# A change to a kernel

A Trainium2 kernel in raw Bass. Each change is traced through the code before it is run; then its result is given, and at the end why.

## The inputs

The reference program's inputs, by name, type and shape:

~~~text
x: float32 [64, 128, 256]
adj: int32 [64, 128, 128]
L0_gnn_ln1_g: float32 [256]
L0_gnn_ln1_b: float32 [256]
L0_gnn_ln2_g: float32 [256]
L0_gnn_ln2_b: float32 [256]
L0_gnn_wq: float32 [256, 256]
L0_gnn_bq: float32 [256]
L0_gnn_wk: float32 [256, 256]
L0_gnn_bk: float32 [256]
L0_gnn_wv: float32 [256, 256]
L0_gnn_bv: float32 [256]
L0_gnn_wo: float32 [256, 256]
L0_gnn_bo: float32 [256]
L0_gnn_w1: float32 [256, 1024]
L0_gnn_b1: float32 [1024]
L0_gnn_w2: float32 [1024, 256]
L0_gnn_b2: float32 [256]
L1_gnn_Wq: float32 [256, 256]
L1_gnn_Wk: float32 [256, 256]
L1_gnn_Wv: float32 [256, 256]
L1_gnn_Wo: float32 [256, 256]
L1_gnn_bo: float32 [256]
L1_gnn_gamma: float32 [256]
L1_gnn_beta: float32 [256]
~~~

## The kernel

This version passes the check below. Parts that the changes do not touch are left out, as marked.

~~~python
import concourse.bass as bass
from concourse import mybir
from contextlib import ExitStack
GRAPHS, NODES, D = 64, 128, 256
HEADS = 8
HD = D // HEADS
HIDDEN = 4 * D
PER = 4
GROUPS = GRAPHS // PER + 1
TOK = PER * NODES
# ... lines 11 to 21 stand in the diff
def pairs(g):
    return range(size(g) // 2)
def graph0(g):
    return 0 if isinstance(g, int) and g == 0 else PER * g - 2
def pair0(g):
    return 0 if isinstance(g, int) and g == 0 else 2 * g - 1
def ln0(g):
    return 0 if isinstance(g, int) and g == 0 else 13 * g - 6
def ln_end(g):
    return ln0(g) + 3 * size(g) + 1
def toks(g):
    return slice(0, NODES * size(g))
def of_pair(q):
    return slice(2 * q, 2 * q + 2)
def build(nc, x, adj, ln1_g, ln1_b, ln2_g, ln2_b, wq, bq, wk, bk, wv, bv, wo, bo, w1, b1, w2, b2,
# ... lines 37 to 39 left out
    def group_of(t, inner, g):
        if isinstance(g, int) and g == 0:
            return t[0:2].rearrange(f"b {inner} -> n b {inner[-1]}")
        if isinstance(g, int) and g == GROUPS - 1:
            return t[GRAPHS - 2:GRAPHS].rearrange(f"b {inner} -> n b {inner[-1]}")
        return t[2:GRAPHS - 2].rearrange(f"(g b) {inner} -> g n b {inner[-1]}", b=PER)[g - 1]
    with ExitStack() as ctx:
        def sb(name, shape, dt=f32):
            return ctx.enter_context(nc.sbuf_tensor(name, shape, dt))
        def sem(name):
            return ctx.enter_context(nc.semaphore(name))
# ... lines 51 to 56 left out
        qk1_p = parts("qk1", [128, KT, D])
        vo1_p = parts("vo1", [128, KT, D])
# ... lines 59 to 64 left out
        cols = {n: vec_cols[:, first_col[n]:first_col[n] + k] for n, _, k in vectors}
        ln1_gs = sb("ln1_gs", [128, KT])
        rows = {n: sb(n + "_r", [128, D]) for n in ("bo", "b2", "bo1", "gamma", "beta")}
        ident = sb("ident", [128, 128])
        minus_half = sb("minus_half", [128, PER])
        probe = sb("probe", [128, 1])
        xs = sb("xs", [128, PER, D])
# ... lines 72 to 78 left out
        x_bo = sb("x_bo", [128, PER, D])
        nx = sb("nx", [128, PER, D])
# ... lines 81 to 90 left out
        x1 = sb("x1", [128, PER, D])
        x1_b2 = sb("x1_b2", [128, PER, D])
        n2T = parts("n2T", [128, KT, TOK])
        hT = parts("hT", [128, HT, TOK])
        x2 = sb("x2", [128, PER, D])
# ... lines 96 to 108 left out
            return flat(t).rearrange("p (t n) -> p t n", t=KT)
        raw = {"wk": x1[:, 0:KT, :], "wq": x1[:, KT:2 * KT, :], "wv": square(pen1[:, :, :]),
               "wq1": x2[:, 0:KT, :], "wk1": x2[:, KT:2 * KT, :],
# ... lines 112 to 118 stand in the diff
        bank = [ctx.enter_context(nc.psum_tensor(f"bank{i}", [128, 512], f32)) for i in range(8)]
        av_bank, wo_bank = 0, 1
        up_bank = (4, 5, 6, 7)
        down_bank = (4, 5)
# ... lines 123 to 138 stand in the diff
        pe_s, pe_pT, pe_av, pe_wo = sem("pe_s"), sem("pe_pT"), sem("pe_av"), sem("pe_wo")
        pe_n2T = sem("pe_n2T")
# ... lines 141 to 145 left out
        act_k, act_q, act_v = sem("act_k"), sem("act_q"), sem("act_v")
        act_p, act_pT = sem("act_p"), sem("act_pT")
        act_n2T = sem("act_n2T")
# ... lines 149 to 152 left out
        ln_dve = {n: sem(f"ln{n}_dve") for n in (1, 2, 3)}
        dve_nxT = sem("dve_nxT")
        dve_s, dve_r, dve_p = sem("dve_s"), sem("dve_r"), sem("dve_p")
        dve_pT, dve_attn, dve_x1 = sem("dve_pT"), sem("dve_attn"), sem("dve_x1")
        dve_n2T = sem("dve_n2T")
        dve_h = sem("dve_h")
        dve_x2 = sem("dve_x2")
# ... lines 160 to 165 left out
        pool_adj, pool_pen0, pool_edge = sem("pool_adj"), sem("pool_pen0"), sem("pool_edge")
        pool_bias = sem("pool_bias")
# ... lines 168 to 182 stand in the diff
                sp.wait_ge(pool_bias, g)
                sp.dma_start(adj_i[:, 0:size(g), :], group_of(adj, "n k", g)).then_inc(adj_load, 16)
            def load_weight(n, dst, src):
                sp.dma_start(dst, src.rearrange("(t p) n -> p t n", p=128)).then_inc(w_load[n], 16)
# ... lines 187 to 208 stand in the diff
            store(0)
            with sp.Fori(4, GROUPS - 1) as g:
                load_adj(g)
# ... lines 212 to 217 left out
            for b, finished, count in ((0, pool_out, 2 * GROUPS), (1, dve_out, 2)):
                sp.wait_ge(finished, count)
                sp.dma_start(out[GRAPHS - 2 + b], y[:, b, :]).then_inc(out_store, 16)
            sp.wait_ge(out_store, 16 * (GROUPS + 1))
        @block.tensor
        def _(pe):
            mm, tr = nc.tensor.matmul, nc.tensor.transpose
# ... lines 225 to 231 left out
            def nodes(b):
                return slice(128 * b, 128 * b + 128)
# ... lines 234 to 239 left out
            def shift_columns(dst, w, b, cols_out):
                for m in range(cols_out):
                    for t in range(KT):
                        last = mm(dst[:, m:m + 1], w(t, m), b[:, t:t + 1], start=(t == 0), stop=(t == KT - 1))
                return last
            def shifts_kq():
# ... lines 246 to 250 left out
                last.then_inc(pe_shift, 1)
            def shift_v():
                pe.wait_ge(w_load["wv"], 16)
                shift_columns(bank[3][:, 0:KT], lambda t, m: raw["wv"][:, t, nodes(m)],
                              cols["ln1_b"], KT).then_inc(pe_shift, 1)
            def shift_bo():
                pe.wait_ge(dve_shift, 6)
                pe.wait_ge(act_q, 2)
                pe.wait_ge(w_load["wo"], 16)
                for t in range(KT):
                    last = mm(bank[4][:, 0:D], bv_cols[:, t, :], wo_f[:, t, :], start=(t == 0), stop=(t == KT - 1))
# ... lines 262 to 294 stand in the diff
                    last = mm3(bank[k_bank[m]][:, toks(g)], both(wk_p, ALL, t, nodes(m)), both(nxT, ALL, t, toks(g)),
                               t == 0, t == KT - 1)
                last.then_inc(pe_k, 1)
            def project_q(g, m, B=False):
                if m == 0:
                    pe.wait_ge(act_k, 2 * g + 1)
# ... lines 301 to 306 left out
            def project_v(g, q):
                if q == 0:
                    pe.wait_ge(dve_nxT, 2 * g + 2)
                for b in (2 * q, 2 * q + 1):
                    for t in range(KT):
                        last = mm3(bank[v_bank[q]][:, row(b)], both(nxT, ALL, t, nodes(b)), both(wv_p, ALL, t),
                                   t == 0, t == KT - 1)
                last.then_inc(pe_v, 1)
            def scores(g, q):
                if q == 0:
# ... lines 317 to 322 stand in the diff
                        part = slice(HD * r, HD * r + HD)
                        last = mm(bank[r][:, nodes(place)], qT[part, t, nodes(b)], kT[part, t, nodes(b)],
                                  start=True, stop=True, tile_position=(HD * r, 0))
                last.then_inc(pe_s, 1)
            def p_transpose(g, q):
                for r in range(HPT):
                    pe.wait_ge(dve_p, 4 * (pair0(g) + q) + r + 1)
                    for place in range(4):
                        last = tr(bank[r][:, nodes(place)], p_s[:, r, place, :], ident[:, :])
                    last.then_inc(pe_pT, 1)
            def attend(g, q):
# ... lines 334 to 342 left out
            def out_project(g, q):
                pe.wait_ge(dve_attn, pair0(g) + q + 1)
                for b in range(2):
                    for t in range(KT):
                        last = mm(bank[wo_bank][:, row(b)], avT[:, 2 * b + t, :], wo_f[:, t, :],
                                  start=(t == 0), stop=(t == KT - 1))
                last.then_inc(pe_wo, 1)
            def n2_transpose(g, P, B):
                if P:
                    pe.wait_ge(act_k, 2 * g + 4)
                if B:
                    pe.wait_ge(act_t, g)
# ... lines 355 to 361 stand in the diff
                    pe.wait_ge(dve_n2T, 2 * g + 2)
                    pe.wait_ge(act_p1T, g)
                elif j == 1 and A:
                    pe.wait_ge(act_v, pair0(g + 1) + size(g + 1) // 2)
                elif j == 2:
                    pe.wait_ge(dve_y, graph0(g) - 2 if not isinstance(g, int) or g > 1 else graph0(g))
                elif j == 3:
                    pe.wait_ge(dve_y, graph0(g))
                elif j >= 4:
                    pe.wait_ge(dve_h, HT * g + j - 3)
# ... lines 372 to 421 left out
            def attend1(g):
# ... lines 423 to 426 left out
                for q in pairs(g):
                    for b in (2 * q, 2 * q + 1):
                        last = mm(bank[av1_bank[q]][:, row(b)], p1T[:, b, :], vo[:, b, :], start=True, stop=True)
                    last.then_inc(pe_av1, 1)
# ... lines 431 to 459 stand in the diff
                    mlp_up(gb, 6, A)
                    mlp_up(gb, 7, A)
                if A2:
# ... lines 463 to 473 stand in the diff
                if A2:
                    p_transpose(ga, 1)
# ... lines 476 to 502 left out
                if P and size(gp) > 2:
                    if B:
                        pe.wait_ge(dve_s1, gb + 1)
# ... lines 506 to 528 stand in the diff
                turn(g + 1, g, g - 1)
            turn(GROUPS - 1, GROUPS - 2, GROUPS - 3)
            turn(None, GROUPS - 1, GROUPS - 2)
            turn(None, None, GROUPS - 1)
        @block.scalar
        def _(act):
            run = nc.scalar.activation
            for n, src, k in vectors:
                act.dma_start(vec_rows[first_col[n]:first_col[n] + k, :], src.rearrange("(t p) -> t p", p=128)).then_inc(vec_load, 16)
            def identity(dst, src, **kw):
                return run(dst, src, ACT.Identity, **kw)
            def high(n, w, gain=None):
                act.wait_ge(w_load[n], 16)
                for t in range(KT):
                    last = run(w[0][:, t, :], raw[n][:, t, :], ACT.Copy, scale=gain[:, t:t + 1])
                last.then_inc(act_hi, 1)
            def high_w1():
                act.wait_ge(w_load["w1"], 32)
# ... lines 547 to 552 stand in the diff
                    last = run(w2_p[0][:, 4 * i:4 * i + 4, :], w2_raw[i], ACT.Copy)
                last.then_inc(act_hi, 1)
# ... lines 555 to 561 stand in the diff
                    act.wait_ge(pe_nxT, 2 * g + t + 1)
                    identity(nxT[0][:, t, toks(g)], bank[nx_bank[t]][:, toks(g)]).then_inc(act_nxT, 1)
            def k_copy(g, t):
                act.wait_ge(pe_k, 2 * g + t + 1)
                if t == 0:
                    act.wait_ge(pe_s, pair0(g))
                run(kT[:, t, toks(g)], bank[k_bank[t]][:, toks(g)], ACT.Identity, bias=cols["bk"][:, t:t + 1]).then_inc(act_k, 1)
            def q_copy(g, t):
                act.wait_ge(pe_q, 2 * g + t + 1)
                run(qT[:, t, toks(g)], bank[q_bank[t]][:, toks(g)], ACT.Identity, bias=cols["bq"][:, t:t + 1]).then_inc(act_q, 1)
            def v_copy(g, q):
                act.wait_ge(pe_v, pair0(g) + q + 1)
                act.wait_ge(pe_av, pair0(g) - 1 if q == 0 and not (isinstance(g, int) and g < 2) else pair0(g))
                identity(v[:, of_pair(q), :, :],
                         bank[v_bank[q]][:, :].rearrange("p (b h d) -> p b h d", b=2, h=HEADS)).then_inc(act_v, 1)
            def exps(g, q, r):
                act.wait_ge(dve_s, 4 * (pair0(g) + q) + r + 1)
                for place in range(4):
                    last = run(bank[r][:, NODES * place:NODES * place + NODES], p_s[:, r, place, :], ACT.Exp, scale=-1.0,
                               bias=neg_max[:, r, place:place + 1], accum_out=psum[:, r, place:place + 1])
                last.then_inc(act_p, 1)
            def pT_copy(g, q, r):
                act.wait_ge(pe_pT, 4 * (pair0(g) + q) + r + 1)
                run(pT[:, r, :, :], bank[r][:, :].rearrange("p (h n) -> p h n", h=4), ACT.Identity).then_inc(act_pT, 1)
# ... lines 586 to 592 stand in the diff
                run(h, h, ACT.Gelu, bias=cols["b1"][:, j:j + 1]).then_inc(act_h, 1)
                act.wait_ge(act_h, HT * g + j + 1)
                act.wait_ge(pe_down, pair0(g))
                identity(hT[0][:, j, toks(g)], h).then_inc(act_h_hi, 1)
            def x2T_copy(g):
                for t in range(KT):
                    act.wait_ge(pe_x2T, 2 * g + t + 1)
                    identity(x2T_f[:, t, toks(g)], bank[x2_bank[t]][:, toks(g)]).then_inc(act_x2T, 1)
# ... lines 601 to 620 left out
            def turn(gp, ga, gb):
                P, A, B = gp is not None, ga is not None, gb is not None
# ... lines 623 to 627 left out
                if A:
                    pT_copy(ga, 0, 0)
                    pT_copy(ga, 0, 2)
                if B:
# ... lines 632 to 642 stand in the diff
                if P:
                    nxT_copy(gp)
# ... lines 645 to 657 left out
                if P:
                    q_copy(gp, 0)
                if A:
# ... lines 661 to 668 stand in the diff
                    exps(gp, 0, 0)
                if B:
# ... lines 671 to 680 left out
            act.wait_ge(dve_cols, 1)
            high("wk", wk_p, cols["ln1_g"])
            act.wait_ge(dve_shift, 1)
# ... lines 684 to 686 left out
            act.wait_ge(dve_shift, 4)
            k_copy(0, 0)
            k_copy(0, 1)
            q_copy(0, 0)
            q_copy(0, 1)
# ... lines 692 to 698 stand in the diff
                turn(g + 1, g, g - 1)
            turn(GROUPS - 1, GROUPS - 2, GROUPS - 3)
            turn(None, GROUPS - 1, GROUPS - 2)
            turn(None, None, GROUPS - 1)
        @block.vector
        def _(dve):
            V = nc.vector
            V.memset(minus_half[:, :], -0.5).then_inc(dve_half, 1)
            def low(dst, src, hi, gain=None):
                if gain is None:
                    return V.tensor_tensor(dst, src, hi.bitcast(f32), ALU.subtract)
                return V.scalar_tensor_tensor(out=dst, in0=src, scalar=gain, in1=hi.bitcast(f32),
                                              op0=ALU.mult, op1=ALU.subtract)
            def shifts_kq():
                dve.wait_ge(pe_shift, 1)
                V.tensor_tensor(cols["bk"], bank[2][:, 0:KT], cols["bk"], ALU.add).then_inc(dve_shift, 1)
                V.tensor_tensor(cols["bq"], bank[2][:, KT:2 * KT], cols["bq"], ALU.add).then_inc(dve_shift, 1)
                dve.wait_ge(dve_shift, 3)
                V.tensor_scalar(cols["bq"], cols["bq"], SCALE0, None, ALU.mult).then_inc(dve_shift, 1)
            def shift_v():
# ... lines 719 to 754 stand in the diff
                    V.bn_stats(lns[n]["stats"][:, b, :], src[:, b, :]).then_inc(ln_dve[n], 1)
            def moments(n, g):
                t, s, k = lns[n], ln_dve[n], size(g)
                dve.wait_ge(s, ln0(g) + k)
                dve.sem_inc(stand_dve, 1)
                for b in range(k):
                    V.bn_aggr(t["mv"][:, b, :], t["stats"][:, b, :]).then_inc(s, 1)
                dve.wait_ge(s, ln0(g) + 2 * k)
                dve.wait_ge(ln_pool[n], g)
                V.tensor_scalar(t["ve"][:, 0:k], t["mv"][:, 0:k, 1], EPS, None, ALU.add).then_inc(s, 1)
            def normed(n, g, src, dst):
                t, s = lns[n], ln_dve[n]
                dve.wait_ge(ln_pool[n], g + 1)
                dve.sem_inc(stand_dve, 1)
# ... lines 769 to 781 stand in the diff
                    low(nxT[1][:, t, toks(g)], bank[nx_bank[t]][:, toks(g)], nxT[0][:, t, toks(g)]).then_inc(dve_nxT, 1)
            def biased(g, q, r):
                dve.wait_ge(pe_s, pair0(g) + q + 1)
# ... lines 785 to 792 left out
            def divided(g, q, r):
                count = 4 * (pair0(g) + q) + r + 1
                dve.wait_ge(act_p, count)
                V.reciprocal(rsum[:, r, :], psum[:, r, :]).then_inc(dve_r, 1)
                dve.wait_ge(dve_r, count)
                V.tensor_tensor(p_s[:, r, :, :], bank[r][:, :].rearrange("p (h n) -> p h n", h=4),
                                rsum[:, r, :, None].to_broadcast([128, 4, NODES]), ALU.mult).then_inc(dve_p, 1)
            def pT_copy(g, q, r):
                dve.wait_ge(pe_pT, 4 * (pair0(g) + q) + r + 1)
                V.tensor_copy(pT[:, r, :, :], bank[r][:, :].rearrange("p (h n) -> p h n", h=4)).then_inc(dve_pT, 1)
            def attn_copy(g, q):
                dve.wait_ge(pe_av, pair0(g) + q + 1)
                V.tensor_copy(avT[:, :, :], bank[av_bank][:, :].rearrange("p (h n) -> p h n", h=4)).then_inc(dve_attn, 1)
            def residual1(g, q, B):
# ... lines 807 to 811 left out
                V.tensor_tensor(x1[:, of_pair(q), :], bank[wo_bank][:, :].rearrange("p (b d) -> p b d", b=2),
                                x_bo[:, of_pair(q), :], ALU.add).then_inc(dve_x1, 1)
            def sums2(g, q):
                dve.wait_ge(dve_x1, pair0(g) + q + 1)
                dve.sem_inc(stand_dve, 1)
                sums(2, x1, (2 * q, 2 * q + 1))
            def norm2(g):
                normed(2, g, x1, nx)
# ... lines 820 to 826 stand in the diff
            def residual2(g, q):
                dve.wait_ge(pe_down, pair0(g) + q + 1)
# ... lines 829 to 831 left out
                V.tensor_tensor(x2[:, of_pair(q), :], bank[down_bank[q]][:, :].rearrange("p (b d) -> p b d", b=2),
                                x1_b2[:, of_pair(q), :], ALU.add).then_inc(dve_x2, 1)
            def x2T_low(g):
                for t in range(KT):
                    dve.wait_ge(act_x2T_hi, 2 * g + t + 1)
                    low(x2T[1][:, t, toks(g)], bank[x2_bank[t]][:, toks(g)], x2T[0][:, t, toks(g)]).then_inc(dve_x2T, 1)
# ... lines 838 to 870 left out
            def finish_last():
                half = y[:, 1, :]
                dve.wait_ge(ln_dve[3], ln_end(GROUPS - 1))
                V.tensor_tensor(half, half, rows["gamma"][:, :], ALU.mult).then_inc(dve_out, 1)
                dve.wait_ge(dve_out, 1)
                V.tensor_tensor(half, half, rows["beta"][:, :], ALU.add).then_inc(dve_out, 1)
            def turn(gp, ga, gb, gc):
                P, A, B, C = gp is not None, ga is not None, gb is not None, gc is not None
                A2 = A and size(ga) > 2
                if C:
# ... lines 881 to 891 stand in the diff
                if C:
# ... lines 893 to 900 stand in the diff
                    h_low(gb, 2)
                if A:
# ... lines 903 to 908 left out
                    norm3(gc)
                if A:
# ... lines 911 to 919 stand in the diff
                    h_low(gb, 5)
                    h_low(gb, 6)
                if A:
                    sums2(ga, 0)
                    if not A2:
                        moments(2, ga)
                if A2:
# ... lines 927 to 934 stand in the diff
                    biased(ga, 1, 3)
                    divided(ga, 1, 0)
                if B:
                    residual2(gb, 0)
                if A2:
                    divided(ga, 1, 1)
                    divided(ga, 1, 2)
# ... lines 942 to 949 stand in the diff
                    pT_copy(ga, 1, 1)
                    pT_copy(ga, 1, 3)
# ... lines 952 to 980 left out
                        residual3(gb, q)
                if P:
# ... lines 983 to 990 stand in the diff
            moments(1, 0)
            dve.wait_ge(dve_cols, 1)
            V.tensor_scalar(ln1_gs[:, :], cols["ln1_g"], SCALE0, None, ALU.mult).then_inc(dve_shift, 1)
            norm1(0)
            low_weight("wk", wk_p, cols["ln1_g"])
            nxT_low(0)
            low_weight("wq", wq_p, ln1_gs)
# ... lines 998 to 1008 stand in the diff
                turn(g + 1, g, g - 1, g - 2)
            turn(GROUPS - 1, GROUPS - 2, GROUPS - 3, GROUPS - 4)
# ... lines 1011 to 1017 left out
        def _(pool):
            P = nc.gpsimd
# ... lines 1020 to 1025 left out
            def rstd(n, g):
                k = size(g)
                pool.wait_ge(ln_dve[n], ln0(g) + 2 * k + 1)
                P.tensor_tensor(lns[n]["rstd"][:, 0:k], lns[n]["ve"][:, 0:k], minus_half[:, 0:k], ALU.pow).then_inc(ln_pool[n], 1)
            def adjacency(g):
# ... lines 1031 to 1038 left out
            def edges(g):
# ... lines 1040 to 1046 left out
            def bias(g):
                k = size(g)
                pool.wait_ge(dve_s, 4 * pair0(g))
                pool.wait_ge(pool_pen0, g + 1)
                pool.wait_ge(pool_edge, 2 * g + 2)
                P.tensor_tensor(bias0[:, 0:k, :], adj_s[:, 0:k, :], pen0[:, 0:k, :], ALU.add).then_inc(pool_bias, 1)
            def mask1(g):
                k = size(g)
                pool.wait_ge(dve_s1, g)
                pool.wait_ge(pool_adj_f, g + 1)
                pool.sem_inc(stand_pool, 1)
                P.tensor_scalar(pen1[:, 0:k, :], adj_f[:, 0:k, :], 0.0, MASKED, ALU.is_equal, ALU.mult).then_inc(pool_pen1, 1)
            def move_up(g):
                k = size(g)
                pool.wait_ge(pool_adj, g + 1)
                pool.wait_ge(pool_pen1, g)
# ... lines 1063 to 1069 stand in the diff
                k = size(g)
                pool.wait_ge(x_load, 16 * g + 16)
                pool.wait_ge(dve_x1, pair0(g))
                P.tensor_tensor(x_bo[:, 0:k, :], xs[:, 0:k, :], row_of("bo", k), ALU.add).then_inc(pool_xbo, 1)
# ... lines 1074 to 1080 stand in the diff
                pool.wait_ge(pe_x2T, 2 * g + 2)
                P.tensor_tensor(x2[:, 0:k, :], x2[:, 0:k, :], row_of("bo1", k), ALU.add).then_inc(pool_x2b, 1)
            def gain(g, graphs):
                pool.wait_ge(ln_dve[3], ln_end(g) - size(g) + graphs)
                P.tensor_tensor(y[:, 0:graphs, :], y[:, 0:graphs, :], row_of("gamma", graphs), ALU.mult).then_inc(pool_out, 1)
            def offset(g, graphs):
                pool.wait_ge(pool_out, 2 * g + 1)
# ... lines 1088 to 1103 stand in the diff
                if P:
                    adjacency(gp)
                    edges(gp)
# ... lines 1107 to 1109 left out
                if A and B:
                    rstd(2, ga)
                    pool.wait_ge(ln_dve[2], ln_end(ga))
# ... lines 1113 to 1118 left out
                    move_up(gp)
            rstd(1, 0)
            adjacency(0)
# ... lines 1122 to 1128 stand in the diff
                turn(g + 1, g, g - 1, g - 2)
            turn(GROUPS - 1, GROUPS - 2, GROUPS - 3, GROUPS - 4)
            turn(None, GROUPS - 1, GROUPS - 2, GROUPS - 3)
# ... lines 1132 to 1154 left out
~~~

## The check

Each version is built for the chip and then run in the instruction-level simulator with its race detector on. The run must end, and the outputs must be finite and agree with the reference within bounds. A version can fail by a data race, a semaphore race, a deadlock, NaN or inf, wrong values, a read of memory that it has not written, or a refusal by the build. The simulator fills memory that was never written with NaN and refuses most reads of bytes that still belong to an earlier tile. The race detector takes semaphore waits and drains, with what follows from them, as order. Queue order serves between TensorE's matmuls and transposes, except in the row-tile case below; on another engine it does not order a compute instruction's write after an earlier compute instruction's read, whatever the distance. It also counts as data races, when nothing orders them, two engines on one PSUM bank and 32-partition quadrant, reads included; two matmuls from different row tiles of one tiling mode into one bank and quadrant; and two Pool instructions in which different Q7 cores both read or both write the same 16 partitions, the cores being counted from each operand's start partition. A wait on an engine's compute instruction covers its earlier compute instructions. Most reads of SBUF or PSUM bytes last written under another tensor's name are refused, padding included.

## Change 1, to the kernel above

~~~diff
--- before.py
+++ after.py
@@ -11,11 +11,13 @@
 KT = D // 128
 HT = HIDDEN // 128
 HPT = 128 // HD
+WARM = 14
 EPS = 1e-5
 SCALE0 = 1.0 / float(HD) ** 0.5
 SCALE1 = 1.0 / float(D) ** 0.5
 MASKED = -1.0e30
-SPLIT = {n: i + 1 for i, n in enumerate(("wk", "wq", "wv", "qk1", "vo1", "w1", "w2"))}
+HI = {n: i + 1 for i, n in enumerate(("wk", "wq", "wv", "w1", "w2", "qk1", "vo1"))}
+LO = {n: i + 1 for i, n in enumerate(("wk", "wq", "wv", "w1", "qk1", "vo1", "w2"))}
 ALL = slice(None)
 def size(g):
     return 2 if isinstance(g, int) and g in (0, GROUPS - 1) else PER
@@ -112,7 +114,7 @@
                "wv1": square(p1[:, :, :]), "wo1": square(p1T[:, :, :])}
         w1_raw = (flat(x2T_f[:, :, :]), flat(tT[:, :, :]))
         w2_raw = (y[:, :, :], vo[:, :, :])
-        l1_T = {"wq1": x1_b2[:, 0:KT, :], "wk1": x1_b2[:, KT:2 * KT, :], "wv1": x1[:, 0:KT, :]}
+        l1_T = {"wq1": x1_b2[:, 0:KT, :], "wk1": x1_b2[:, KT:2 * KT, :], "wv1": x2[:, 0:KT, :]}
         bv_cols = x1[:, KT, :].rearrange("p (t n) -> p t n", t=KT)
         lns = {n: dict(stats=sb(f"stats{n}", [128, PER, 6]), mv=sb(f"mv{n}", [128, PER, 2]),
                        ve=sb(f"ve{n}", [128, PER]), rstd=sb(f"rstd{n}", [128, PER])) for n in (1, 2, 3)}
@@ -123,16 +125,20 @@
         nx_bank, k_bank, q_bank, v_bank = (6, 7), (5, 6), (5, 4), (6, 5)
         x2_bank, t_bank, s1_bank, vo_bank = (7, 4), (7, 4), 5, (6, 7)
         p1_bank, av1_bank, n2_bank = 4, (6, 7), (6, 7)
+        l1_bank, l1_mm_bank, first_n2_bank = (5, 4, 5), (7, 6), (2, 3)
+        def n2_at(g):
+            return first_n2_bank if isinstance(g, int) and g == 0 else n2_bank
         w_load = {n: sem(f"{n}_load") for n in ("wk", "wq", "wv", "wo", "w1", "w2", "l1")}
-        vec_load, row_load = sem("vec_load"), sem("row_load")
-        x_load, x_bo_load = sem("x_load"), sem("x_bo_load")
+        vec_load, row_load, bo_load = sem("vec_load"), sem("row_load"), sem("bo_load")
+        x_load = sem("x_load")
         adj_load = sem("adj_load")
         out_store = sem("out_store")
         dve_half, pool_ident = sem("dve_half"), sem("pool_ident")
         pe_cols, dve_cols = sem("pe_cols"), sem("dve_cols")
         act_hi, dve_lo = sem("act_hi"), sem("dve_lo")
         pe_shift, dve_shift = sem("pe_shift"), sem("dve_shift")
-        pe_l1, pe_l1_mm, dve_l1 = sem("pe_l1"), sem("pe_l1_mm"), sem("dve_l1")
+        pe_l1, pe_l1_mm = sem("pe_l1"), sem("pe_l1_mm")
+        dve_l1, act_l1 = sem("dve_l1"), sem("act_l1")
         stand_dve, stand_pool = sem("stand_dve"), sem("stand_pool")
         pe_nxT = sem("pe_nxT")
         pe_k, pe_q, pe_v = sem("pe_k"), sem("pe_q"), sem("pe_v")
@@ -168,15 +174,15 @@
         pool_pen1, pool_adj_f = sem("pool_pen1"), sem("pool_adj_f")
         pool_xbo, pool_x1b, pool_x2b = sem("pool_xbo"), sem("pool_x1b"), sem("pool_x2b")
         pool_out = sem("pool_out")
-        row_loads = [(rows["bo"], bo), (rows["b2"], b2), (rows["bo1"], bo1), (rows["gamma"], gamma),
+        row_loads = [(rows["b2"], b2), (rows["bo1"], bo1), (rows["gamma"], gamma),
                      (rows["beta"], beta)]
         VECS_ALL, ROWS_ALL, L1_ALL = 16 * len(vectors), 16 * len(row_loads), 16 * 4
         block = ctx.enter_context(nc.Block())
         @block.sync
         def _(sp):
             def load_x(g):
-                sp.wait_ge(ln_dve[1], ln0(g))
                 if not (isinstance(g, int) and g <= 1):
+                    sp.wait_ge(ln_dve[1], ln0(g))
                     sp.wait_ge(pool_xbo, g)
                 sp.dma_start(xs[:, 0:size(g), :], group_of(x, "n d", g)).then_inc(x_load, 16)
             def load_adj(g):
@@ -187,22 +193,24 @@
             def store(g):
                 sp.wait_ge(pool_out, 2 * g + 2)
                 sp.dma_start(group_of(out, "n d", g), y[:, 0:size(g), :]).then_inc(out_store, 16)
-            load_x(0)
+            def load_row(dst, src, signal):
+                sp.dma_start(dst[:, :], src.rearrange("(a d) -> a d", a=1).to_broadcast([128, D])).then_inc(signal, 16)
+            sp.dma_start(x_bo[:, 0:2, :], group_of(x, "n d", 0)).then_inc(x_load, 16)
             for n, src in (("wk", wk), ("wq", wq), ("wv", wv)):
                 load_weight(n, raw[n], src)
             load_adj(0)
-            sp.dma_start(x_bo[:, 0:2, :], group_of(x, "n d", 0)).then_inc(x_bo_load, 16)
+            load_x(1)
             load_weight("wo", wo_f[:, :, :], wo)
+            load_row(rows["bo"], bo, bo_load)
+            for t in range(KT):
+                sp.dma_start(w1_raw[t], w1[128 * t:128 * t + 128]).then_inc(w_load["w1"], 16)
             for n, src in (("wq1", wq1), ("wk1", wk1), ("wv1", wv1), ("wo1", wo1)):
                 sp.dma_start(raw[n], src.rearrange("(t p) n -> p t n", p=128)).then_inc(w_load["l1"], 16)
-            for dst, src in row_loads:
-                sp.dma_start(dst[:, :], src.rearrange("(a d) -> a d", a=1).to_broadcast([128, D])).then_inc(row_load, 16)
-            for t in range(KT):
-                sp.dma_start(w1_raw[t], w1[128 * t:128 * t + 128]).then_inc(w_load["w1"], 16)
-            load_x(1)
+            load_adj(1)
             for i in range(2):
                 load_weight("w2", w2_raw[i], w2[HIDDEN // 2 * i:HIDDEN // 2 * (i + 1)])
-            load_adj(1)
+            for dst, src in row_loads:
+                load_row(dst, src, row_load)
             for g in range(2, 4):
                 load_adj(g)
                 load_x(g)
@@ -262,33 +270,48 @@
                 last.then_inc(pe_shift, 1)
             def shifts_up():
                 pe.wait_ge(w_load["w1"], 32)
-                shift_columns(bank[5], lambda t, m: w1_raw[t][:, nodes(m)], cols["ln2_b"], HT).then_inc(pe_shift, 1)
+                pe.wait_ge(dve_nxT, 2)
+                shift_columns(bank[7], lambda t, m: w1_raw[t][:, nodes(m)], cols["ln2_b"], HT).then_inc(pe_shift, 1)
+            def warm(k):
+                for _ in range(k):
+                    mm(bank[0][:, 0:128], ident[:, :], ident[:, :], start=True, stop=True)
             def l1_transpose(i):
                 pe.wait_ge(w_load["l1"], L1_ALL)
-                if i == 0:
-                    pe.wait_ge(act_v, 1)
+                if i == 1:
+                    pe.wait_ge(dve_shift, 7)
                 elif i == 2:
                     pe.wait_ge(dve_l1, 1)
                 for c in range(KT):
                     for r in range(KT):
-                        last = tr(bank[6 + i % 2][:, D * c + 128 * r:D * c + 128 * r + 128],
+                        last = tr(bank[l1_bank[i]][:, D * c + 128 * r:D * c + 128 * r + 128],
                                   raw[("wq1", "wk1", "wv1")[i]][:, r, 128 * c:128 * c + 128], ident[:, :])
                 last.then_inc(pe_l1, 1)
             def l1_product(k):
-                pe.wait_ge(dve_l1, 2 + k)
+                if k == 0:
+                    pe.wait_ge(dve_l1, 1)
+                    pe.wait_ge(act_l1, 1)
+                    pe.wait_ge(dve_nxT, 4)
+                else:
+                    pe.wait_ge(act_l1, 2)
+                    pe.wait_ge(act_k, 4)
                 n, rhs = (("wq1", l1_T["wk1"]), ("wv1", raw["wo1"]))[k]
                 for m in range(KT):
                     for c in range(KT):
-                        last = mm(bank[7 - k][:, D * m:D * m + D], l1_T[n][:, c, 128 * m:128 * m + 128],
+                        last = mm(bank[l1_mm_bank[k]][:, D * m:D * m + D], l1_T[n][:, c, 128 * m:128 * m + 128],
                                   rhs[:, c, :], start=(c == 0), stop=(c == KT - 1))
                 last.then_inc(pe_l1_mm, 1)
             def norm_transpose(g):
+                if isinstance(g, int) and g == 1:
+                    pe.wait_ge(act_v, 1)
+                    pe.wait_ge(dve_shift, 8)
                 pe.wait_ge(ln_dve[1], ln_end(g))
                 for t in range(KT):
                     for b in range(size(g)):
                         last = tr(bank[nx_bank[t]][:, nodes(b)], nx[:, b, 128 * t:128 * t + 128], ident[:, :])
                     last.then_inc(pe_nxT, 1)
             def project_k(g, m, first=False):
+                if m == 0 and isinstance(g, int) and g == 1:
+                    pe.wait_ge(act_l1, 2)
                 if m == 1 and not first:
                     pe.wait_ge(act_v, pair0(g) + 1)
                 for t in range(KT):
@@ -317,6 +340,8 @@
                     pe.wait_ge(act_k, 2 * g + 2)
                     pe.wait_ge(act_q, 2 * g + 2)
                 pe.wait_ge(dve_x1, pair0(g) + q)
+                if isinstance(g, int) and g == 1:
+                    pe.wait_ge(dve_n2T, 2)
                 for place in range(4):
                     b, t = 2 * q + place // 2, place % 2
                     for r in range(HPT):
@@ -355,7 +380,7 @@
                 pe.wait_ge(ln_dve[2], ln_end(g))
                 for t in range(KT):
                     for b in range(size(g)):
-                        last = tr(bank[n2_bank[t]][:, nodes(b)], nx[:, b, 128 * t:128 * t + 128], ident[:, :])
+                        last = tr(bank[n2_at(g)[t]][:, nodes(b)], nx[:, b, 128 * t:128 * t + 128], ident[:, :])
                     last.then_inc(pe_n2T, 1)
             def mlp_up(g, j, A):
                 if j == 0:
@@ -431,29 +456,18 @@
             def turn(gp, ga, gb):
                 P, A, B = gp is not None, ga is not None, gb is not None
                 A2 = A and size(ga) > 2
-                if B:
-                    if isinstance(gb, int) and gb == 0:
-                        pe.wait_ge(dve_lo, SPLIT["w1"])
-                    for j in range(4):
-                        mlp_up(gb, j, A)
-                else:
-                    shift_bo()
-                    shifts_up()
-                    l1_transpose(0)
-                    l1_transpose(1)
+                for j in range(4):
+                    if isinstance(gb, int) and gb == 0 and j != 1:
+                        pe.wait_ge(dve_lo, LO[("w1", None, "vo1", "qk1")[j]])
+                    mlp_up(gb, j, A)
                 if A:
                     p_transpose(ga, 0)
                 if B:
                     mlp_up(gb, 4, A)
-                else:
-                    l1_transpose(2)
                 if A:
                     attend(ga, 0)
                 if B:
                     mlp_up(gb, 5, A)
-                else:
-                    l1_product(0)
-                    l1_product(1)
                 if A:
                     out_project(ga, 0)
                 if B:
@@ -463,11 +477,9 @@
                     scores(ga, 1)
                 if B:
                     if isinstance(gb, int) and gb == 0:
-                        pe.wait_ge(dve_lo, SPLIT["w2"])
+                        pe.wait_ge(dve_lo, LO["w2"])
                     mlp_down(gb, 0)
                 if P:
-                    if not B:
-                        pe.wait_ge(dve_lo, SPLIT["vo1"])
                     norm_transpose(gp)
                 if B and size(gb) > 2:
                     mlp_down(gb, 1)
@@ -506,23 +518,43 @@
                     project_v(gp, 1)
                 if B:
                     attend1(gb)
+            pe.wait_ge(pool_ident, 2)
+            warm(WARM)
             vector_columns()
             shifts_kq()
+            warm(4)
             norm_transpose(0)
             shift_v()
             pe.wait_ge(dve_nxT, 2)
-            pe.wait_ge(dve_lo, SPLIT["wk"])
+            pe.wait_ge(dve_lo, LO["wk"])
             project_k(0, 0)
             project_k(0, 1, first=True)
-            pe.wait_ge(dve_lo, SPLIT["wq"])
+            pe.wait_ge(dve_lo, LO["wq"])
             project_q(0, 0)
             project_q(0, 1)
-            pe.wait_ge(dve_lo, SPLIT["wv"])
-            pe.wait_ge(act_k, 2)
-            project_v(0, 0)
             pe.wait_ge(dve_shift, 5)
             scores(0, 0)
-            turn(1, 0, None)
+            pe.wait_ge(dve_lo, LO["wv"])
+            project_v(0, 0)
+            shift_bo()
+            shifts_up()
+            l1_transpose(0)
+            norm_transpose(1)
+            l1_transpose(1)
+            p_transpose(0, 0)
+            attend(0, 0)
+            l1_transpose(2)
+            out_project(0, 0)
+            project_v(1, 0)
+            project_k(1, 0)
+            project_k(1, 1)
+            n2_transpose(0, False, False)
+            project_q(1, 0)
+            project_q(1, 1)
+            l1_product(0)
+            scores(1, 0)
+            l1_product(1)
+            project_v(1, 1)
             turn(2, 1, 0)
             turn(3, 2, 1)
             with pe.Fori(3, GROUPS - 2) as g:
@@ -547,6 +579,9 @@
                 for t in range(KT):
                     last = run(w1_p[0][:, t, :], w1_raw[t], ACT.Copy, scale=cols["ln2_g"][:, t:t + 1])
                 last.then_inc(act_hi, 1)
+            def l1_copy(i, n):
+                act.wait_ge(pe_l1, 1 + i)
+                run(l1_T[n], bank[l1_bank[i]][:, :].rearrange("p (c d) -> p c d", c=KT), ACT.Identity).then_inc(act_l1, 1)
             def high_w2():
                 act.wait_ge(w_load["w2"], 32)
                 for i in range(2):
@@ -555,7 +590,7 @@
             def layer1_high(k):
                 w, scale = ((qk1_p, SCALE1), (vo1_p, 1.0))[k]
                 act.wait_ge(pe_l1_mm, 1 + k)
-                run(w[0][:, :, :], bank[7 - k][:, :].rearrange("p (m d) -> p m d", m=KT), ACT.Copy,
+                run(w[0][:, :, :], bank[l1_mm_bank[k]][:, :].rearrange("p (m d) -> p m d", m=KT), ACT.Copy,
                     scale=scale).then_inc(act_hi, 1)
             def nxT_copy(g):
                 for t in range(KT):
@@ -586,7 +621,7 @@
             def n2T_copy(g):
                 for t in range(KT):
                     act.wait_ge(pe_n2T, 2 * g + t + 1)
-                    identity(n2T[0][:, t, toks(g)], bank[n2_bank[t]][:, toks(g)]).then_inc(act_n2T, 1)
+                    identity(n2T[0][:, t, toks(g)], bank[n2_at(g)[t]][:, toks(g)]).then_inc(act_n2T, 1)
             def gelu(g, j):
                 act.wait_ge(pe_up, HT * g + j + 1)
                 h = bank[up_bank[j % 4]][:, toks(g)]
@@ -632,11 +667,6 @@
                     for j in range(2, HT):
                         gelu(gb, j)
                     run(probe[:, :], minus_half[:, 0:1], ACT.Exp)
-                else:
-                    layer1_high(0)
-                    layer1_high(1)
-                    act.wait_ge(dve_cols, 1)
-                    high_w1()
                 if A2:
                     for r in range(HPT):
                         exps(ga, 1, r)
@@ -661,8 +691,6 @@
                     n2T_copy(ga)
                 if P:
                     q_copy(gp, 1)
-                if not B:
-                    high_w2()
                 if B:
                     exps1(gb)
                 if P:
@@ -692,7 +720,26 @@
             v_copy(0, 0)
             for r in range(HPT):
                 exps(0, 0, r)
-            turn(1, 0, None)
+            pT_copy(0, 0, 0)
+            nxT_copy(1)
+            pT_copy(0, 0, 2)
+            l1_copy(1, "wk1")
+            high_w1()
+            l1_copy(2, "wv1")
+            v_copy(1, 0)
+            k_copy(1, 0)
+            k_copy(1, 1)
+            n2T_copy(0)
+            q_copy(1, 0)
+            q_copy(1, 1)
+            high_w2()
+            layer1_high(0)
+            exps(1, 0, 0)
+            exps(1, 0, 1)
+            layer1_high(1)
+            v_copy(1, 1)
+            exps(1, 0, 2)
+            exps(1, 0, 3)
             turn(2, 1, 0)
             turn(3, 2, 1)
             with act.Fori(3, GROUPS - 2) as g:
@@ -719,36 +766,36 @@
                 dve.wait_ge(pe_shift, 2)
                 V.tensor_tensor(cols["bv"], bank[3][:, 0:KT], cols["bv"], ALU.add).then_inc(dve_shift, 1)
                 dve.wait_ge(dve_shift, 5)
-                dve.wait_ge(dve_lo, SPLIT["wq"])
+                dve.wait_ge(dve_lo, LO["wq"])
                 V.tensor_copy(bv_cols, cols["bv"][:, :, None].to_broadcast([128, KT, 128])).then_inc(dve_shift, 1)
             def shift_bo():
                 dve.wait_ge(pe_shift, 3)
-                dve.wait_ge(row_load, ROWS_ALL)
+                dve.wait_ge(bo_load, 16)
                 V.tensor_tensor(rows["bo"][:, :], bank[4][:, 0:D], rows["bo"][:, :], ALU.add).then_inc(dve_shift, 1)
             def shifts_up():
                 dve.wait_ge(pe_shift, 4)
-                V.tensor_tensor(cols["b1"], bank[5][:, 0:HT], cols["b1"], ALU.add).then_inc(dve_shift, 1)
+                V.tensor_tensor(cols["b1"], bank[7][:, 0:HT], cols["b1"], ALU.add).then_inc(dve_shift, 1)
             def low_weight(n, w, gain):
-                dve.wait_ge(act_hi, SPLIT[n])
+                dve.wait_ge(act_hi, HI[n])
                 for t in range(KT):
                     last = low(w[1][:, t, :], raw[n][:, t, :], w[0][:, t, :], gain[:, t:t + 1])
                 last.then_inc(dve_lo, 1)
             def low_w1():
-                dve.wait_ge(act_hi, SPLIT["w1"])
+                dve.wait_ge(act_hi, HI["w1"])
                 for t in range(KT):
                     last = low(w1_p[1][:, t, :], w1_raw[t], w1_p[0][:, t, :], cols["ln2_g"][:, t:t + 1])
                 last.then_inc(dve_lo, 1)
             def low_w2():
-                dve.wait_ge(act_hi, SPLIT["w2"])
+                dve.wait_ge(act_hi, HI["w2"])
                 for i in range(2):
                     last = low(w2_p[1][:, 4 * i:4 * i + 4, :], w2_raw[i], w2_p[0][:, 4 * i:4 * i + 4, :])
                 last.then_inc(dve_lo, 1)
             def l1_copy(i, n):
                 dve.wait_ge(pe_l1, 1 + i)
-                V.tensor_copy(l1_T[n], bank[6 + i % 2][:, :].rearrange("p (c d) -> p c d", c=KT)).then_inc(dve_l1, 1)
+                V.tensor_copy(l1_T[n], bank[l1_bank[i]][:, :].rearrange("p (c d) -> p c d", c=KT)).then_inc(dve_l1, 1)
             def l1_low(k, n, w, scale):
-                dve.wait_ge(act_hi, SPLIT[n])
-                low(w[1][:, :, :], bank[7 - k][:, :].rearrange("p (m d) -> p m d", m=KT), w[0][:, :, :],
+                dve.wait_ge(act_hi, HI[n])
+                low(w[1][:, :, :], bank[l1_mm_bank[k]][:, :].rearrange("p (m d) -> p m d", m=KT), w[0][:, :, :],
                     scale).then_inc(dve_lo, 1)
             def sums(n, src, graphs):
                 for b in graphs:
@@ -769,13 +816,15 @@
                 for b in range(size(g)):
                     V.tensor_scalar(dst[:, b, :], src[:, b, :], t["mv"][:, b, 0:1], t["rstd"][:, b:b + 1],
                                     ALU.subtract, ALU.mult).then_inc(s, 1)
+            def x_of(g):
+                return x_bo if isinstance(g, int) and g == 0 else xs
             def sums1(g):
                 dve.wait_ge(x_load, 16 * g + 16)
-                sums(1, xs, range(size(g)))
+                sums(1, x_of(g), range(size(g)))
             def norm1(g):
                 if not (isinstance(g, int) and g < 2):
                     dve.wait_ge(pe_n2T, 2 * g - 2)
-                normed(1, g, xs, nx)
+                normed(1, g, x_of(g), nx)
             def nxT_low(g):
                 for t in range(KT):
                     dve.wait_ge(act_nxT, 2 * g + t + 1)
@@ -820,7 +869,7 @@
             def n2T_low(g):
                 for t in range(KT):
                     dve.wait_ge(act_n2T, 2 * g + t + 1)
-                    low(n2T[1][:, t, toks(g)], bank[n2_bank[t]][:, toks(g)], n2T[0][:, t, toks(g)]).then_inc(dve_n2T, 1)
+                    low(n2T[1][:, t, toks(g)], bank[n2_at(g)[t]][:, toks(g)], n2T[0][:, t, toks(g)]).then_inc(dve_n2T, 1)
             def h_low(g, j):
                 dve.wait_ge(act_h_hi, HT * g + j + 1)
                 low(hT[1][:, j, toks(g)], bank[up_bank[j % 4]][:, toks(g)], hT[0][:, j, toks(g)]).then_inc(dve_h, 1)
@@ -881,11 +930,6 @@
                     sums3(gc)
                 if B:
                     h_low(gb, 0)
-                else:
-                    shift_bo()
-                    shifts_up()
-                    l1_copy(0, "wq1")
-                    l1_copy(1, "wk1")
                 if A:
                     pT_copy(ga, 0, 1)
                     pT_copy(ga, 0, 3)
@@ -893,8 +937,6 @@
                     moments(3, gc)
                 if B:
                     h_low(gb, 1)
-                else:
-                    l1_copy(2, "wv1")
                 if P:
                     sums1(gp)
                 if B:
@@ -911,9 +953,6 @@
                     residual1(ga, 0, B)
                 if B:
                     h_low(gb, 4)
-                else:
-                    l1_low(0, "qk1", qk1_p, SCALE1)
-                    l1_low(1, "vo1", vo1_p, 1.0)
                 if P:
                     norm1(gp)
                 if B:
@@ -927,8 +966,6 @@
                     biased(ga, 1, 0)
                 if B:
                     h_low(gb, 7)
-                else:
-                    low_w1()
                 if A2:
                     biased(ga, 1, 1)
                     biased(ga, 1, 2)
@@ -942,8 +979,6 @@
                     divided(ga, 1, 3)
                 if P:
                     nxT_low(gp)
-                if not B:
-                    norm2(ga)
                 if B and size(gb) > 2:
                     residual2(gb, 1)
                 if A2:
@@ -983,8 +1018,6 @@
                     divided(gp, 0, 1)
                     divided(gp, 0, 2)
                     divided(gp, 0, 3)
-                if not B:
-                    low_w2()
             dve.wait_ge(pe_cols, 1)
             V.tensor_copy(vec_cols[:, :], bank[4][:, 0:COLS]).then_inc(dve_cols, 1)
             sums1(0)
@@ -998,11 +1031,39 @@
             shifts_kq()
             low_weight("wv", wv_p, cols["ln1_g"])
             shift_v()
+            sums1(1)
+            moments(1, 1)
             for r in range(HPT):
                 biased(0, 0, r)
-            for r in range(HPT):
-                divided(0, 0, r)
-            turn(1, 0, None, None)
+            shift_bo()
+            norm1(1)
+            divided(0, 0, 0)
+            shifts_up()
+            divided(0, 0, 1)
+            divided(0, 0, 2)
+            pT_copy(0, 0, 1)
+            divided(0, 0, 3)
+            l1_copy(0, "wq1")
+            pT_copy(0, 0, 3)
+            nxT_low(1)
+            attn_copy(0, 0)
+            residual1(0, 0, False)
+            sums2(0, 0)
+            moments(2, 0)
+            low_w1()
+            norm2(0)
+            n2T_low(0)
+            l1_low(0, "qk1", qk1_p, SCALE1)
+            biased(1, 0, 0)
+            biased(1, 0, 1)
+            biased(1, 0, 2)
+            l1_low(1, "vo1", vo1_p, 1.0)
+            biased(1, 0, 3)
+            divided(1, 0, 0)
+            low_w2()
+            divided(1, 0, 1)
+            divided(1, 0, 2)
+            divided(1, 0, 3)
             turn(2, 1, 0, None)
             turn(3, 2, 1, 0)
             with dve.Fori(3, GROUPS - 2) as g:
@@ -1063,7 +1124,7 @@
                 pool.sem_inc(stand_pool, 1)
                 P.tensor_copy(adj_f[:, 0:k, :], adj_g[:, 0:k, :]).then_inc(pool_adj_f, 1)
             def first_x_plus_bo():
-                pool.wait_ge(x_bo_load, 16)
+                pool.wait_ge(ln_dve[1], ln_end(0))
                 pool.wait_ge(dve_shift, 7)
                 P.tensor_tensor(x_bo[:, 0:2, :], x_bo[:, 0:2, :], row_of("bo", 2), ALU.add).then_inc(pool_xbo, 1)
             def x_plus_bo(g):
@@ -1074,7 +1135,11 @@
             def x1_plus_b2(g):
                 k = size(g)
                 pool.wait_ge(dve_x1, pair0(g) + k // 2)
-                pool.wait_ge(dve_x2, pair0(g))
+                if isinstance(g, int) and g == 0:
+                    pool.wait_ge(row_load, ROWS_ALL)
+                    pool.wait_ge(pe_l1_mm, 1)
+                else:
+                    pool.wait_ge(dve_x2, pair0(g))
                 P.tensor_tensor(x1_b2[:, 0:k, :], x1[:, 0:k, :], row_of("b2", k), ALU.add).then_inc(pool_x1b, 1)
             def x2_plus_bo(g):
                 k = size(g)
@@ -1088,16 +1153,11 @@
                 P.tensor_tensor(y[:, 0:graphs, :], y[:, 0:graphs, :], row_of("beta", graphs), ALU.add).then_inc(pool_out, 1)
             def turn(gp, ga, gb, gc):
                 P, A, B, C = gp is not None, ga is not None, gb is not None, gc is not None
-                if not B:
-                    first_x_plus_bo()
                 if C:
                     rstd(3, gc)
                 if P:
                     rstd(1, gp)
                     pool.wait_ge(ln_dve[1], ln_end(gp))
-                if not B:
-                    rstd(2, ga)
-                    pool.wait_ge(ln_dve[2], ln_end(ga))
                 if C:
                     gain(gc, size(gc))
                     offset(gc, size(gc))
@@ -1122,7 +1182,18 @@
             edges(0)
             bias(0)
             move_up(0)
-            turn(1, 0, None, None)
+            rstd(1, 1)
+            pool.wait_ge(ln_dve[1], ln_end(1))
+            first_x_plus_bo()
+            adjacency(1)
+            edges(1)
+            bias(1)
+            rstd(2, 0)
+            pool.wait_ge(ln_dve[2], ln_end(0))
+            x_plus_bo(1)
+            x1_plus_b2(0)
+            mask1(0)
+            move_up(1)
             turn(2, 1, 0, None)
             turn(3, 2, 1, 0)
             with pool.Fori(3, GROUPS - 2) as g:
~~~

### Trace

1. Hunks in order.
   - Constants: `WARM`; `SPLIT` becomes `HI` and `LO`. `l1_T["wv1"]` moves to `x2[:, 0:KT]`. New bank tuples (5,4,5), (7,6), (2,3).
   - Semaphores: `x_bo_load` goes; `bo_load` and `act_l1` come.
   - SP: `load_x` loses its `ln_dve[1]` wait for g<=1. Graph pair 0 loads once, into `x_bo`, on `x_load`. `load_x(1)`, w1, l1, adj(1), w2 and the rows are reordered.
   - PE: warm matmuls on bank 0, changed waits, and the first turn written out flat.
   - ACT, DVE and Pool: flat first turn; `l1_copy` on ACT; `x_of`; new waits in `first_x_plus_bo` and `x1_plus_b2`.

2. Weight counters. ACT order is wk, wq, wv, `high_w1`, `high_w2`, `layer1_high(0)`, `layer1_high(1)`, matching `HI` 1..7. DVE order is wk, wq, wv, `low_w1`, qk1, vo1, `low_w2`, matching `LO` 1..7. In `turn(2,1,0)`, j=0 waits 4, j=2 waits 6 and j=3 waits 5. These cover w1, then bank 6 (vo1 read) and bank 7 (qk1 read).

3. Does `l1_T["wv1"]` overwrite a live raw `wq1` in `x2[:, 0:KT]`? ACT's `l1_copy(2, "wv1")` waits `pe_l1` >= 3, after `l1_transpose(0)` read it. Product 1 reads it after `act_l1` 2. The first later x2 writer is `residual2(0,0)`, behind `pe_down`, which follows product 1 on PE. Ordered.

4. `x1_b2` holds the transposed wq1 and wk1. DVE writes the first and ACT the second; product 0 waits for both. Pool's `x1_plus_b2(0)` waits `pe_l1_mm` >= 1 and `row_load` before overwriting. Nothing is left open there.

5. Banks 4 and 5. `l1_transpose(0)` uses bank 5 after `shift_bo` waited `act_q` 2. `l1_transpose(1)` uses bank 4 after `dve_shift` 7, DVE's read of `bank[4]`. `l1_transpose(2)` returns to bank 5 after `dve_l1` 1. `project_k(1,0)` takes bank 5 after `act_l1` 2. `project_v(1,1)` takes bank 5 after `scores(1,0)` waited `act_q` 4.

6. Banks 6 and 7. `shifts_up` uses bank 7 after `dve_nxT` 2. `norm_transpose(1)` waits `act_v` 1 for bank 6 and `dve_shift` 8 for bank 7. Product 0 uses bank 7 after `dve_nxT` 4. Product 1 uses bank 6 after `act_k` 4, covering ACT's earlier `v_copy(1,0)` as well.

7. Banks 2 and 3 take `n2_transpose(0)`. Could `scores(1,0)` overwrite them before the low copy? Its added `dve_n2T` >= 2 covers both DVE reads. The front side rests on `attend` waiting for the pT copies; those lines are left out.

8. Warm matmuls write bank 0 from `ident` after `pool_ident` 2. The first `scores` waits on `act_k`, which followed later PE projections, so the warm matmuls have finished. A 128-row tile and a 32-row tile are also different tiling modes.

9. LN state. `norm1(1)` rewrites `nx` after `nxT_low(0)`, which waited through `act_nxT` on the transposes. `norm2(0)` rewrites it after `nxT_low(1)`. `first_x_plus_bo` waits `ln_end(0)` = 0+6+1 = 7, so normalisation of `x_bo` has ended. `x_plus_bo(1)` waits `dve_x1` 1, after `residual1(0,0)` read `x_bo`.

10. Cycle check. SP blocks at `load_adj(1)` on `pool_bias` 1; `bias(0)` needs adjacency 0, already issued. w2 and rows follow. Pool's `rstd(1,1)` needs `moments(1,1)`, placed before `biased(0,0,0)` and needing x(1). ACT's `high_w2` needs w2, and DVE's qk1 low comes later. No cycle appears in the printed lines.

11. `x_load`. SP issues `sp.dma_start(x_bo[:, 0:2, :], ...).then_inc(x_load, 16)`, three weight loads and adj(0), then `load_x(1)` with `.then_inc(x_load, 16)`. `load_x(1)` formerly waited `ln_dve[1]` >= `ln0(1)` = 7. That value came only after `norm1(0)`, hence after the `x_load` >= 16 wait had passed. The diff places the wait inside `if not (isinstance(g, int) and g <= 1)`, so g=1 skips it.

12. Is the removed wait needed beyond reuse of `xs`? `xs` is free, since `x_of(0)` is `x_bo`. The semaphore is another matter: `sums1(0)` waits `x_load` >= 16*0+16 = 16 while two transfers may each add up to 16. The Trainium skill's DMA page states that each transfer's increments arrive per SDMA engine, and that two DMAs in flight on one semaphore let a wait pass before the first has landed.

13. Does anything between the two order them? `load_weight` has no wait, and `load_adj(0)` waits `pool_bias` >= 0, met at once. The same page says completion is not FIFO per issuing engine, so a shared SP queue does not close it. For example, 12 increments from `x_bo` plus 4 from `xs` reach 16 while four engines' rows of `x_bo` are outstanding.

14. Other shared DMA semaphores. `w_load["w1"]` is waited at 32, l1 at 64 and rows at `ROWS_ALL`: full totals only. `bo_load` has one transfer. `load_x(2)` waits `ln0(2)` = 20, reached after the `x_load` >= 32 wait. Only the 16 wait on `x_load` is ambiguous.

15. Weighing. Aliases, weight counters and bank reuse close on printed waits, the front side of banks 2 and 3 apart. The fault left is that `x_load` >= 16 can be met by increments of either of two unordered DMAs. It is met at the first layer-norm read, before anything else doubtful. The forecast is a semaphore race; the residual chance of passing is that the detector treats two SP transfers far apart on one queue as ordered.

Verdict before the run: it fails with a semaphore race (chance of passing: 30 in 100).

### Result

The version failed with a semaphore race.

~~~text
SemaphoreRace: DVE (I-3479) waits for semaphore $110 x_load >= 16, which can be met by SP (I-52) (incremented it to 16) and also by SP (I-58) (incremented it to 32): on hardware the wait may pass after either.
~~~

## Trying a fix

Steps 12 and 13 found this fault. I-3479 is the wait of `sums1(0)` on `x_load` >= 16; I-52 is the `x_bo` transfer and I-58 is `load_x(1)`, whose former wait step 11 shows removed. I-58 must follow I-52's counted increments.

~~~diff
--- before.py
+++ after.py
@@ -200,4 +200,5 @@
                 load_weight(n, raw[n], src)
             load_adj(0)
+            sp.wait_ge(x_load, 16)
             load_x(1)
             load_weight("wo", wo_f[:, :, :], wo)
~~~

The new wait orders I-58 after I-52's full count, so 16 has one meaning and all later counts stay unchanged. `load_x(2)` still waits on `ln_dve[1]` and `pool_xbo`. The wait needs only the first transfer, so it adds no cycle, although it holds back the later loads on SP. The remaining risk is a data race or wrong bank order in the flat first turn, partly in left-out lines, which the first fault hid. Chance of passing: 82 in 100.

The patched version passed the check.

The run confirms that one wait on SP closes the race; the patched version was not run on a chip. The patch cures the fault but gives up an overlap: `load_x(1)` and every later SP load are issued only once `x_bo` has landed. "I-58 must follow I-52's counted increments" is too strong: following the wait in `sums1(0)` also serves, as would a semaphore of its own for the first transfer, with the later `x_load` thresholds lowered by 16.

## Why change 1 failed

For a wait for at least a count that DMAs in flight must meet, an uncounted DMA increment is safe only when ordered after the wait or after the increments that the wait counted. The message applies this rule, and the Trainium skill's DMA page gives the hardware reason: the second transfer's early engine completions can fill the count before the first has fully landed. Before the change, `ln_dve[1]` >= 7 (2 sums, 2 aggregates, 1 epsilon add, 2 normalisations) put the second load after DVE's wait. On a chip, `bn_stats` could read stale parts of `x_bo`; not run.

The trace in hindsight. The forecast before the first run was right. Steps 11 to 13 decided it, and they hold. The counts recompute: ln0(1) = 7, ln0(2) = 20, ln_end(0) = 7. The example of 12 + 4 increments fits the skill page's account of 16 engine completions. Step 7 leaned on left-out lines of `attend`, and step 10 limited itself to printed lines. Step 14 gave no account of `adj_load` or `vec_load`. The doubt in step 15, that the detector might treat far-apart SP transfers as ordered, is settled by the message. The patched version keeps the bank plan, aliases and flat first turn, and the check found no second fault there.

To carry over. When a wait on a buffer's release is dropped because the buffer is now free, check whether it also kept two DMAs on one semaphore from being in flight together before an intermediate threshold is waited on.
